# A change to a kernel

A Trainium2 kernel in Tile. Each change is traced through the code before it is run; then its result is given, and at the end why.

## The inputs

From the reference program:

~~~python
kernel_name = 'mk_flamingo_gated_d1_seqx_r4_f1fa02'
~~~

The reference program's inputs, by name, type and shape:

~~~text
x: float32 [4, 512, 512]
ctx_2048: float32 [4, 512, 512]
g_xattn: float32 [1]
g_ffn: float32 [1]
L0_xattn_ln_w: float32 [512]
L0_xattn_ln_b: float32 [512]
L0_xattn_wq: float32 [2048, 512]
L0_xattn_wq_scale: float32 []
L0_xattn_q_in_scale: float32 [512]
L0_xattn_wqx: float32 [2048, 512]
L0_xattn_wqx_scale: float32 []
L0_xattn_qx_in_scale: float32 [512]
L0_xattn_wk: float32 [1024, 512]
L0_xattn_wk_scale: float32 []
L0_xattn_k_in_scale: float32 [512]
L0_xattn_wv: float32 [1024, 512]
L0_xattn_wv_scale: float32 []
L0_xattn_v_in_scale: float32 [512]
L0_xattn_w_kv_x: float32 [2048, 512]
L0_xattn_qln_w: float32 [128]
L0_xattn_qln_b: float32 [128]
L0_xattn_kln_w: float32 [128]
L0_xattn_kln_b: float32 [128]
L0_xattn_qxln_w: float32 [128]
L0_xattn_qxln_b: float32 [128]
L0_xattn_kxln_w: float32 [128]
L0_xattn_kxln_b: float32 [128]
L0_xattn_wproj: float32 [512, 4096]
L0_xattn_proj_w_scale: float32 []
L0_xattn_proj_in_scale: float32 []
L0_xattn_proj_smooth: float32 [4096]
L0_ffn_w_gate_up: float32 [4096, 512]
L0_ffn_w_down: float32 [512, 2048]
~~~

## The kernel

This version passes the check below. Parts that the changes do not touch are left out, as marked.

~~~python
from contextlib import ExitStack
from functools import partial
import concourse.bass as bass
import concourse.tile as tile
from concourse import mybir
from concourse.masks import make_identity
from concourse._compat import with_exitstack
F32 = mybir.dt.float32
F16 = mybir.dt.float16
BF16 = mybir.dt.bfloat16
U16 = mybir.dt.uint16
AF = mybir.ActivationFunctionType
ALU = mybir.AluOpType
AX = mybir.AxisListType
PSUM = bass.MemoryType.PSUM
DRAM = bass.MemoryType.DRAM
B, S, H = 4, 512, 512
G, HPG, D = 8, 2, 128
NIC = H // 128
NT = S // 128
NCH = 2 * G * HPG
F = 2048
EPS = 1e-5
MAGIC = 1.5 * 2.0**23
ROUND7 = 1.5 * 2.0**30
FP8_TOP = 448.0 / 256.0
# ... lines 27 to 53 stand in the diff
    "td": [2, 2, 2, 0],
# ... lines 55 to 63 stand in the diff
    def __init__(self, tc, engine):
        self.tc, self.engine = tc, engine
    def __getattr__(self, name):
        f = getattr(self.engine, name)
        def call(*args, **kw):
            ins = f(*args, **kw)
            if self.on[0]:
                self.tc.keep_in_program_order(ins)
            return ins
        return call
@with_exitstack
def flamingo_kernel(
# ... lines 76 to 84 left out
    wall: bass.AP,
    qk_wb: bass.AP,
    smooth: bass.AP,
    wproj: bass.AP,
    wgu: bass.AP,
    wdn: bass.AP,
    out: bass.AP,
# ... lines 92 to 104 stand in the diff
    v.memset(ones, 1.0)
    ident16 = const.tile([128, 128], F16, name="ident16")
    v.tensor_copy(ident16, ident)
    mhalf = const.tile([128, 2, 3], F32, name="mhalf")
    v.memset(mhalf, -0.5)
    mhalf4 = const.tile([128, NT], F32, name="mhalf4")
    v.memset(mhalf4, -0.5)
    warm = const.tile([128, 1], F32, name="warm")
    sc.activation(warm, mhalf4[:, 0:1], AF.Exp)
    pp_p = ctx.enter_context(tc.tile_pool(name="pp_p", bufs=1, space=PSUM))
    keep = ctx.enter_context(ExitStack())
    xap = keep.enter_context(tc.tile_pool(name="xap", bufs=4))
    ptp = keep.enter_context(tc.tile_pool(name="ptp", bufs=3))
    attn = ctx.enter_context(ExitStack())
    pp_o = keep.enter_context(tc.tile_pool(name="pp_o", bufs=1, space=PSUM))
    zp = attn.enter_context(tc.tile_pool(name="zp", bufs=2))
    wfp = attn.enter_context(tc.tile_pool(name="wfp", bufs=4))
    def load_x(b):
        zs = []
        for tt in range(NT):
            xt = zp.tile([128, H], F32, name="xt", tag="xt", bufs=4)
            sy.dma_start(out=xt, in_=x[b * S + tt * 128 : b * S + tt * 128 + 128])
            zs.append(xt)
        return zs
    icol = const.tile([128, 4, NIC], F32, name="icol")
    sc.dma_start(out=icol, in_=in_cols)
    x_tiles = {0: load_x(0)}
    scl = const.tile([128, 8], F32, name="scl")
    sc.dma_start(out=scl[:, 0:6], in_=scales.broadcast_to((128, 6)))
    lnwb = const.tile([128, 2, NIC], F32, name="lnwb")
    sc.dma_start(out=lnwb, in_=ln_wb)
    def load_w(ty, g, ic, queue):
        wf = wfp.tile([128, 512], F32, name="wf")
        queue.dma_start(out=wf, in_=wall[ty, g, :, ic])
        return wf
# ... lines 140 to 145 stand in the diff
    sy.dma_start(out=smo, in_=smooth)
    tg = const.tile([128, 2], F32, name="tg")
    gk, hk, ck = [const.tile([128, 2, 128], F32, name=n) for n in ("gk", "hk", "ck")]
    cb = const.tile([128, 2], F32, name="cb")
    wmax = const.tile([128, 4], F32, name="wmax")
    rwmax = const.tile([128, 4], F32, name="rwmax")
    rs = const.tile([128, 4, NIC], F32, name="rs")
    lnq = const.tile([128, 2, 4, NIC], F32, name="lnq")
    sw = const.tile([128, 2, NIC, 3], F32, name="sw")
    swv = const.tile([128, 2, NIC], F32, name="swv")
    cs = const.tile([128, 4], F32, name="cs")
    rcs = const.tile([128, 4], F32, name="rcs")
    epsv = const.tile([128, 2, 2, 3], F32, name="epsv")
    rsm = const.tile([128, NCH], F32, name="rsm")
# ... lines 160 to 163 left out
    def consts_first():
        m4 = const.tile([128, 4], F32, name="m4")
        v.tensor_reduce(m4, icol, AX.X, ALU.max)
        mt = pp_o.tile([128, S], F32, name="mt", tag="po", bufs=1)
        pe.transpose(mt[0:4, 0:128], m4, ident)
        v.reciprocal(rs, icol)
        yield
        mx = const.tile([4, 1], F32, name="mx4")
        v.tensor_reduce(mx, mt[0:4, 0:128], AX.X, ALU.max)
        v.tensor_scalar(rs, rs, 2.0**-8, None, ALU.mult)
        dg = const.tile([4, 4], F32, name="dg")
        v.tensor_scalar(dg, ident[0:4, 0:4], mx, None, ALU.mult)
        pe.matmul(mt[:, 128:132], ones[0:4, :], dg, start=True, stop=True)
        yield
        v.tensor_copy(wmax, mt[:, 128:132])
        yield
        v.reciprocal(rwmax, wmax)
        yield
        for dst, t in (
            (sw[:, 0, :, 0], 0),
            (sw[:, 0, :, 1], 0),
            (sw[:, 0, :, 2], 1),
            (swv[:, 0], 2),
        ):
            v.tensor_scalar(dst, icol[:, t], rwmax[:, t : t + 1], None, ALU.mult)
    def consts_ln():
        for i in range(2):
# ... lines 191 to 208 stand in the diff
        rt = pp_o.tile([128, S], F32, name="rt", tag="po", bufs=1)
# ... lines 210 to 222 stand in the diff
        gp.tensor_tensor(hk, qb, kb, ALU.mult)
        v.tensor_reduce(cb, hk, AX.X, ALU.add)
        gp.tensor_tensor(hk, qw, kb, ALU.mult)
        h0 = const.tile([128, 2, 1], F32, name="h0")
        gp.tensor_copy(h0, hk[:, :, 0:1])
        gp.tensor_tensor(hk, hk, h0.broadcast_to((128, 2, 128)), ALU.subtract)
    def consts_gates():
        sc.activation(tg, gt, AF.Tanh)
        v.tensor_scalar(psc, psc, tg[:, 0:1], 256.0, ALU.mult, ALU.mult)
    wsum = const.tile([128, 48], F32, name="wsum")
    with attn as ph:
        wqp = ph.enter_context(tc.tile_pool(name="wqp", bufs=4))
        qkp = ph.enter_context(tc.tile_pool(name="qkp", bufs=3))
        n_blocks = [0]
        vp = ph.enter_context(tc.tile_pool(name="vp", bufs=1))
        v_tiles = [vp.tile([128, NT, 132], F32, name=f"vv{i}") for i in range(4)]
        for t in v_tiles:
            gp.memset(t[:, :, 128:130], 1.0)
        nk = ph.enter_context(tc.tile_pool(name="nk", bufs=1))
        z_tiles = [nk.tile([128, 3, 2, 128], F32, name=f"z{i}") for i in range(2)]
        for t in z_tiles:
            gp.memset(t[:, 0:2, :, 0:1], 1.0)
# ... lines 245 to 251 stand in the diff
        xa = {}
        wts = {}
# ... lines 254 to 357 stand in the diff
                    sy.dma_start(out=c, in_=ctxT[b, ic * 128 : ic * 128 + 128])
                    cf.append(c)
                return t_, cf
            for b in range(B):
# ... lines 362 to 414 stand in the diff
                self.qk = qkp.tile([128, NT // 2, 7, 2, 128], F16, name="qk")
                self.v = v_tiles[n_blocks[0] % 4]
                n_blocks[0] += 1
        class Pair:
            def __init__(self, k):
# ... lines 420 to 426 stand in the diff
                    self.ps = [pp_p.tile([128, 512], F32, name="ps_p", tag=f"pp{i}") for i in range(2)]
# ... lines 428 to 442 stand in the diff
                                pe.matmul(
# ... lines 444 to 451 stand in the diff
                    jk = zp.tile([128, 128], F32, name="jk", tag="jk", bufs=2)
                    sc.activation(
                        jk,
                        self.ps[i][:, s * 128 : s * 128 + 128],
                        AF.Square,
                        accum_out=self.ss[:, i, 0, s : s + 1],
                    )
            def var(self, i):
                ss = self.ss[:, i]
                v.scalar_tensor_tensor(
                    ss[:, 1], ss[:, 0], 1.0 / 128, epsv[:, self.ty, 0], ALU.mult, ALU.add
                )
                gp.tensor_tensor(ss[:, 2], ss[:, 1], mhalf[:, 0], ALU.pow)
            def vals(self, i):
                sc.copy(self.v[:, self.pr * 2 + i, 0:128], self.ps[i][:, 384:512])
            def out(self, i):
                ty, ps, z, r = self.ty, self.ps[i], self.z[:, :, i], self.ss[:, i, 2]
                for s in range(2):
                    sc.activation(
                        z[:, s, 1:128], ps[:, s * 128 + 1 : s * 128 + 128], AF.Copy, scale=r[:, s : s + 1]
                    )
                y, j = [zp.tile([128, 128], F32, name=n, tag=n, bufs=2) for n in ("y", "yj")]
                k = ps[:, 256:384]
                v.scalar_tensor_tensor(y, k, r[:, 2:3], gk[:, ty], ALU.mult, ALU.mult)
                v.scalar_tensor_tensor(
                    j, k, r[:, 2:3], ck[:, ty], ALU.mult, ALU.mult, accum_out=self.acc[:, i]
                )
                v.scalar_tensor_tensor(z[:, 2], y, y[:, 0:1], hk[:, ty], ALU.subtract, ALU.add)
            def split(self, low=None):
                z, hl = self.z, hl_tiles[self.k % 2]
                gp.tensor_tensor(
                    z[:, 2, :, 0:1], self.acc, cb[:, self.ty : self.ty + 1].broadcast_to((128, 2, 1)), ALU.add
                )
                sc.copy(hl[:, 0:3], z)
                gp.tensor_copy(hl[:, 6, :, 1:128], z[:, 2, :, 1:128])
                (low or gp).tensor_tensor(hl[:, 3:6], z, hl[:, 0:3], ALU.subtract)
            def turn(self):
                hl = hl_tiles[self.k % 2]
                so.dma_start_transpose(
                    self.qk[:, self.pr].rearrange("p c i q -> p (c i) q"),
                    hl.rearrange("p c i d -> p (c i d)"),
                )
        class Unit:
            def __init__(self, blk, j):
                self.blk, self.j = blk, j
                self.pt = ptp.tile([128, 2, NT, 256], F32, name="pt")
                self.ob = cp.tile([128, NT, 128], BF16, name="ob", bufs=3)
                self.ps, self.po = {}, {}
            def scores(self, h):
                qk, j = self.blk.qk, self.j
                ps = self.ps[h] = pp_s.tile([128, NT, 256], F32, name="ps_s")
                for t in range(NT):
                    for n, (kc, qc) in enumerate(((2, j), (5, j))):
                        pe.matmul(
# ... lines 506 to 510 left out
                            skip_group_check=True,
# ... lines 512 to 525 left out
            def shift(self, h):
                self.nm = sm.tile([128, 2], F16, name="nm", bufs=4)
                v.tensor_reduce(self.nm, self.mt, AX.X, ALU.max, negate=True)
# ... lines 529 to 532 left out
            def shift_mm(self, h):
                qk, ps = self.blk.qk, self.ps[h]
                for t in range(NT):
                    pe.matmul(
# ... lines 537 to 541 left out
                        skip_group_check=True,
# ... lines 543 to 545 left out
            def pv(self, h):
                vv, pt = self.blk.v, self.pt
                po = self.po[h] = pp_o.tile([128, 2, 132], F32, name="po", tag="po", bufs=1)
                for i in range(2):
                    for t in range(NT):
                        pe.matmul(
# ... lines 552 to 556 left out
                            skip_group_check=True,
                        )
            def evac(self, h):
                blk, po = self.blk, self.po.pop(h)
# ... lines 561 to 580 left out
            def turn_out(self):
                self.ot = cp.tile([128, NT, 128], F16, name="ot", bufs=2)
                so.dma_start_transpose(self.ot, self.oh.rearrange("p t d -> p (t d)"))
            def store(self):
                blk = self.blk
                c = blk.ty * 16 + blk.g * 2 + self.j
                sc.dma_start(out=cat_d[blk.b][:, :, c].rearrange("t d q -> d t q"), in_=self.ot)
        def weights(groups):
            todo = [(ty, g, ic) for ty, g in groups for ic in range(NIC)]
            got = []
            def load():
                if todo:
                    got.append(load_w(*todo.pop(0), sc))
            load()
            yield
# ... lines 596 to 608 stand in the diff
            for i in range(49):
                if wt is not None:
                    sc.activation(wt, wt, AF.Abs, accum_out=wsum[:, i - 1 : i])
                if i < 48:
                    src = (wgu if i < 32 else wdn).rearrange("p a b -> p (a b)")
                    wt = zp.tile([128, 512], F32, name="wt", tag="xt", bufs=4)
                    sc.dma_start(out=wt, in_=src[:, i % 32 * 512 : i % 32 * 512 + 512])
                yield
        def run(gen):
            if gen is not None:
                for _ in gen:
                    pass
        order = [(0, int(cfg["ord"][i]), int(cfg["ord"][i + 1])) for i in range(0, len(cfg["ord"]), 2)]
# ... lines 622 to 624 left out
        def pair_block(k):
            m = k // 2
            if m not in blocks:
                blocks[m] = Block(*order[m])
            return blocks[m]
        n_steps = 2 * len(order)
        groups = [(ty, g) for ty in range(2) for g in range(G)]
        n_self = 2 * G * B
        def go(gen, n=1):
            for _ in range(n):
                next(gen, None)
        plan = {}
        def put(gen, point, n=1):
            plan.setdefault(point, []).append((gen, n))
        LEAD = 9
        def background(point):
            for gen, n in plan.pop(point, ()):
                go(gen, n)
        units = {}
        turned = []
        split = []
        tiles = [[], [], []]
        def together(a, b):
            a, b = iter(a), iter(b)
            live = True
            while live:
                live = next(a, 0) is None
                live = (next(b, 0) is None) or live
        def half(n):
            return (units[n // 2], n % 2) if 0 <= n < 2 * n_steps else (None, 0)
# ... lines 655 to 661 stand in the diff
                background(5 * s + 2 * h + LEAD)
                w1, w2, w3 = [x.pop(0) if x else None for x in tiles]
                if u0:
                    u0.scores(h0)
                    u0.top(h0)
                if w2:
                    w2[0].out(w2[1])
                    tiles[2].append(w2)
                if w1:
                    w1[0].sq(w1[1])
                if u2:
                    u2.pv(h2)
                if u0:
                    u0.top_turn()
                    u0.shift(h0)
                    u0.shift_put(h0)
                if split:
                    split.pop().turn()
                if w1:
                    w1[0].vals(w1[1])
                if u1:
                    u1.shift_mm(h1)
                    u1.exps(h1)
                if w1:
# ... lines 686 to 693 stand in the diff
                if h == 0 and u3:
                    run(u3.quant())
                    u3.turn_out()
                    turned.append(units.pop((n - 3) // 2))
                    if len(turned) > 1:
# ... lines 699 to 778 stand in the diff
        for b in range(B):
            s = 5 * (n_self - 10 + 3 * b)
            put(c, s - 1)
            for i in cfg["cp"]:
                put(c, s + i)
        w = abs_sums()
        for s in range(n_self + 4, n_steps):
            put(w, 5 * s + 3)
        consts_gates()
        wp = [None] * 3
        cats, early = {}, {}
        def load_cat(i):
            if i in (0, 1):
                pool, tag = wqp, "wq"
            else:
                pool, tag = (ptp, "pt") if (i - 2) % 4 else (xap, "xa")
            cats[i] = pool.tile([128, NCH, 128], F16, name="cat", tag=tag)
            sy.dma_start(out=cats[i], in_=cat_d[i // NT][i % NT])
        def proj2_mm(ps, t, chunks=range(NCH)):
            for c in chunks:
# ... lines 799 to 813 stand in the diff
                wp[i] = xap.tile([128, 12, H], F16, name="wp", tag="xa")
                n = min(12, NCH - 12 * i)
                gp.dma_start(out=wp[i][:, 0:n], in_=wproj[:, 12 * i : 12 * i + n])
            if to_go == 9:
# ... lines 818 to 820 left out
            if to_go == 4:
                load_cat(2)
                early.update({i: pp_p.tile([128, 512], F32, name="ps_p", tag=f"pp{i}") for i in range(2)})
            for i, chunks in cfg["early"].get(str(to_go), ()):
                proj2_mm(early[i], i, range(*chunks))
        for point in sorted(plan):
# ... lines 827 to 830 left out
        Ordered.on[0] = False
    with ExitStack() as ph:
        ffp = ph.enter_context(tc.tile_pool(name="ffp", bufs=1, side="right"))
        x1p = ph.enter_context(tc.tile_pool(name="x1p", bufs=2, side="right"))
        sm = ph.enter_context(tc.tile_pool(name="sm2", bufs=4, side="right"))
        stg = ph.enter_context(ExitStack())
        wtp = stg.enter_context(tc.tile_pool(name="wtp", bufs=cfg["wb"], side="right"))
        pj = ph.enter_context(tc.tile_pool(name="pj", bufs=2, space=PSUM, side="right"))
# ... lines 839 to 916 left out
        Ordered.on[0] = bool(cfg["o2"])
        k = 0
        for _ in range(cfg["wb"]):
            load_wt()
        tiles, terns = [], []
# ... lines 922 to 941 left out
        Ordered.on[0] = False
# ... lines 943 to 997 left out
_OUTS = [((B * S, H), "float32")]
# ... lines 999 to 1005 left out
    wall = np.stack(
        [
            np.concatenate([rows(w) for w in ws], axis=3)
            for ws in (
                (p["wq"].reshape(G, HPG * D, H), p["wk"].reshape(G, D, H), p["wv"].reshape(G, D, H)),
                (p["wqx"].reshape(G, HPG * D, H), kvx[0], kvx[1]),
# ... lines 1012 to 1033 left out
def kernel(**inputs):
# ... lines 1035 to 1041 left out
    for i, a in enumerate(_layout(inputs)):
        a = _np.ascontiguousarray(a)
        arrays[f"in_{i}_dram"] = a
        args.append(nc.dram_tensor(f"in_{i}_dram", a.shape, _mybir.dt.from_np(a.dtype), kind="ExternalInput").ap())
    for i, (shape, dtype) in enumerate(_OUTS):
        dt = _mybir.dt.from_np(_np.dtype(dtype))
        args.append(nc.dram_tensor(f"out_{i}_dram", shape, dt, kind="ExternalOutput").ap())
# ... lines 1049 to 1051 left out
    got = tuple(r.results[0][f"out_{i}_dram"] for i in range(len(_OUTS)))
    return got[0].reshape(B, S, H)
~~~

## The check

Each version is built for the chip and then run in the instruction-level simulator with its race detector on. The run must end, and the outputs must be finite and agree with the reference within bounds. A version can fail by a data race, a semaphore race, a deadlock, NaN or inf, wrong values, a read of memory that it has not written, or a refusal by the build. The simulator fills memory that was never written with NaN and refuses most reads of bytes that still belong to an earlier tile. Tile gives a tile its slot at its first write; tiles of one tag take their slots in the order in which the code first writes them, while other ready work may be reordered; a deadlock over slots is found when the kernel is built. The race detector takes semaphore waits and drains, with what follows from them, as order. Queue order serves between TensorE's matmuls and transposes, except in the row-tile case below; on another engine it does not order a compute instruction's write after an earlier compute instruction's read, whatever the distance. It also counts as data races, when nothing orders them, two engines on one PSUM bank and 32-partition quadrant, reads included; two matmuls from different row tiles of one tiling mode into one bank and quadrant; and two Pool instructions in which different Q7 cores both read or both write the same 16 partitions, the cores being counted from each operand's start partition. A wait on an engine's compute instruction covers its earlier compute instructions. Most reads of SBUF or PSUM bytes last written under another tensor's name are refused, padding included.

## Change 1, to the kernel above

~~~diff
--- before.py
+++ after.py
@@ -27,27 +27,8 @@
 NUDGE = 1.0 + 2.0**-14
 KVX_SCALE = 2.0**8
 PLAN = {
-    "a": [-100, -100, -100, -100, -100, -100, -100, -100, -100, -100, -100, -100, -100, -100, -100, -100,
-        -100, -100, -100, -100, -100, -100, -100, -100],
-    "w1": [-100, -100, -100, -100, -100, -100, -100, -99, -99, -99, -99, -99, -95, -95, -87, -86],
-    "a1": [-99, -98, -97, -96, -96, -96, -96, -88, -87, -86, -85, -85, -85, -85, -85, -85, -84, -84, -84,
-        0, 1, 1, 2, 2, 2, 2, 2, 2, 3, 3, 5, 5, 5, 6, 7, 7, 7, 7, 8, 8],
-    "w2": [-4, 0, 1, 2, 3, 6, 11, 11, 11, 15, 16, 16, 16, 17, 18, 20],
-    "a2": [7, 7, 10, 13, 14, 14, 14, 15, 16, 17, 18, 20, 24, 26, 30, 30, 31, 31, 31, 33, 33, 34, 37, 41,
-        41, 43, 43, 45, 45, 45, 47, 47, 53, 53, 53, 53, 54, 55, 57, 61],
-    "a3": [55, 55, 55, 55, 55, 58, 58, 58, 60, 60, 60, 61, 63, 70, 70, 70, 70, 70, 70, 71, 73, 75, 75,
-        75, 75, 75, 78, 80, 81, 84, 84, 84, 84, 84, 84, 87, 88, 92, 92, 93],
-    "w3": [21, 22, 23, 23, 23, 25, 26, 31, 33, 43],
-    "anch": ["P0", "Q0", "P1", "H0", "R", "V0", "H1", "O0", "Q1", "-", "V1", "S0", "O1", "-", "S1", "P2"],
     "ord": "00101101202131300222120333321323",
-    "dv": [2, 4, 6, 7, 9, 20, 21, 22, 23, 24, 25, 26, 27, 28, 30, 32, 35, 36, 37, 38, 41, 44, 47],
-    "nv": [0, 1, 2, 3],
     "l3": "---pvppv",
-    "m1": "s",
-    "m2": "v",
-    "l1": "p",
-    "l2": "p",
-    "p0": 19,
     "early": {"4": [[0, [0, 16]]], "3": [[0, [16, 32]]], "2": [[1, [0, 16]]], "1": [[1, [16, 32]]]},
     "tn": 2,
     "tt": [0, 1, 1, 1, 1, 1, 1, 2, 1, 2, 1, 2, 2, 1, 1, 0],
@@ -55,9 +36,11 @@
     "wb": 3,
     "rev": 0,
     "o2": 1,
-    "vl": 3,
     "cp": [4, 5, 9, 10],
-    "cl": "pppp",
+    "extra": [2],
+    "bs": "svsv",
+    "ws": "sss",
+    "bg": [1.5, 2.1],
 }
 class Ordered:
     on = [False]
@@ -92,13 +75,13 @@
 ):
     nc = tc.nc
     cfg = PLAN
-    v, sc, pe, so = [Ordered(tc, e) for e in (nc.vector, nc.scalar, nc.tensor, nc.sync)]
-    gp, sy = nc.gpsimd, nc.sync
+    v, sc, pe, gp, so = [Ordered(tc, e) for e in (nc.vector, nc.scalar, nc.tensor, nc.gpsimd, nc.sync)]
+    sy = nc.sync
     const = ctx.enter_context(tc.tile_pool(name="const", bufs=1))
     dram = ctx.enter_context(tc.tile_pool(name="dram", bufs=1, space=DRAM))
     cat_d = [dram.tile([NT, 128, NCH, 128], F16, name=f"cat_d{b}") for b in range(B)]
     rsm_d = dram.tile([NCH, 128], F32, name="rsm_d")
-    qx_d = [dram.tile([128, NIC, S], F16, name=f"qx_d{b}") for b in range(B)]
+    qx_d = [dram.tile([128, NIC, S], BF16, name=f"qx_d{b}") for b in range(B)]
     ident = const.tile([128, 128], F32, name="ident")
     make_identity(nc, ident)
     ones = const.tile([128, 128], F32, name="ones")
@@ -140,6 +123,9 @@
     wf0 = [load_w(0, 0, ic, sc) for ic in range(NIC)]
     wb = ptp.tile([128, 2, 2, 384], F32, name="wb", tag="pt")
     sy.dma_start(out=wb, in_=qk_wb.broadcast_to((128, 2, 2, 384)))
+    wt1 = ptp.tile([128, NIC, 512], F32, name="wt1", tag="pt")
+    for ic in range(NIC):
+        sy.dma_start(out=wt1[:, ic], in_=wall[0, 1, :, ic])
     gt = const.tile([128, 2], F32, name="gt")
     sy.dma_start(out=gt, in_=gates.broadcast_to((128, 2)))
     smo = const.tile([128, NCH], F32, name="smo")
@@ -191,18 +177,22 @@
             v.tensor_tensor(
                 lnq[:, i], rs, lnwb[:, i : i + 1].broadcast_to((128, 4, NIC)), ALU.mult
             )
-    def consts_rest(load_rsr):
+    def consts_eps():
         for dst, t in ((sw[:, 1, :, 0], 3), (sw[:, 1, :, 1], 3)):
             v.tensor_scalar(dst, icol[:, t], rwmax[:, t : t + 1], None, ALU.mult)
         v.tensor_tensor(cs, wmax, scl[:, 0:4], ALU.mult)
-        v.reciprocal(rsm, smo)
         v.tensor_scalar(cs, cs, 256.0, None, ALU.mult)
         v.tensor_tensor(psc, scl[:, 4:5], scl[:, 5:6], ALU.mult)
         v.reciprocal(rcs, cs)
+        v.tensor_tensor(rcs, rcs, rcs, ALU.mult)
+        for ty, s, t in ((0, 0, 0), (0, 1, 0), (0, 2, 1), (1, 0, 3), (1, 1, 3)):
+            for i in range(2):
+                v.tensor_scalar(epsv[:, ty, i, s : s + 1], rcs[:, t : t + 1], EPS, None, ALU.mult)
+    def consts_out(load_rsr):
+        v.reciprocal(rsm, smo)
         v.tensor_scalar(
             rsm[:, 0:16], rsm[:, 0:16], cs[:, 2:3], 2.0**-8, ALU.mult, ALU.mult
         )
-        v.tensor_tensor(rcs, rcs, rcs, ALU.mult)
         v.tensor_scalar(
             rsm[:, 16:32], rsm[:, 16:32], 2.0**-8 / KVX_SCALE, None, ALU.mult
         )
@@ -210,13 +200,11 @@
         pe.transpose(rt[0:NCH, 0:128], rsm, ident)
         rr = const.tile([NCH, 128], F32, name="rr")
         v.tensor_copy(rr, rt[0:NCH, 0:128])
-        sy.dma_start(out=rsm_d, in_=rr)
+        so.dma_start(out=rsm_d, in_=rr)
         for i in range(2):
             load_rsr(i)
-        for ty, s, t in ((0, 0, 0), (0, 1, 0), (0, 2, 1), (1, 0, 3), (1, 1, 3)):
-            for i in range(2):
-                v.tensor_scalar(epsv[:, ty, i, s : s + 1], rcs[:, t : t + 1], EPS, None, ALU.mult)
     def consts_keys():
+        sc.activation(wb[:, :, :, 0:128], wb[:, :, :, 0:128], AF.Copy, scale=D**-0.5)
         qw, qb, kw, kb = [wb[:, i, :, a : a + 128] for a in (0, 256) for i in range(2)]
         gp.tensor_tensor(gk, qw, kw, ALU.mult)
         gp.tensor_tensor(ck, qb, kw, ALU.mult)
@@ -245,7 +233,6 @@
         hl_tiles = [nk.tile([128, 7, 2, 128], F16, name=f"hl{i}") for i in range(2)]
         for t in hl_tiles:
             gp.memset(t[:, 6, :, 0:1], 1.0)
-        ep = ph.enter_context(tc.tile_pool(name="ep", bufs=4))
         cp = ph.enter_context(tc.tile_pool(name="cp", bufs=2))
         sm = ph.enter_context(tc.tile_pool(name="sm", bufs=4))
         pp_s = ph.enter_context(tc.tile_pool(name="pp_s", bufs=2, space=PSUM))
@@ -254,104 +241,92 @@
         rsr = {}
         def load_rsr(i):
             rsr[i] = cp.tile([128, 8, 128], F32, name="rsr", bufs=2)
-            sy.dma_start(
+            so.dma_start(
                 out=rsr[i].rearrange("p c d -> p (c d)"),
                 in_=rsm_d[8 * i : 8 * i + 8].rearrange("c (o d) -> o (c d)", o=1).broadcast_to((128, 1024)),
             )
-        def prep_self(b):
-            t_ = xa[0, b] = xap.tile([128, NIC, 3, S], F16, name="xa")
-            zs = x_tiles.pop(b, None) or load_x(b)
-            yield
-            mv = sm.tile([128, NT, 2], F32, name="mv1")
-            for tt in range(NT):
+        class Batch:
+            def __init__(self, b):
+                self.b = b
+                self.xa = xa[0, b] = xap.tile([128, NIC, 3, S], F16, name="xa")
+                self.zs = x_tiles.pop(b, None) or load_x(b)
+                self.mv = sm.tile([128, NT, 2], F32, name="mv1")
+                self.t2 = sm.tile([128, 3, NT], F32, name="t21")
+                self.yb = {}
+            def stats(self, tt):
                 st = sm.tile([128, 6], F32, name="st1")
-                v.bn_stats(st, zs[tt])
-                if tt:
-                    v.bn_aggr(mv[:, tt - 1], st_)
-                st_ = st
-                yield
-            v.bn_aggr(mv[:, NT - 1], st_)
-            yield
-            t2 = sm.tile([128, 3, NT], F32, name="t21")
-            v.tensor_scalar(t2[:, 0], mv[:, :, 1], 1.0 + EPS, EPS * EPS, ALU.mult, ALU.add)
-            gp.tensor_tensor(t2[:, 1], t2[:, 0], mhalf4, ALU.pow)
-            yield
-            v.scalar_tensor_tensor(t2[:, 2], mv[:, :, 0], -1.0, t2[:, 1], ALU.mult, ALU.mult)
-            yield
-            for tt in range(NT):
-                r, m = t2[:, 1, tt : tt + 1], t2[:, 2, tt : tt + 1]
-                if tt % 2 if b == 0 else tt in cfg["nv"]:
-                    v.tensor_scalar(zs[tt], zs[tt], r, m, ALU.mult, ALU.add)
+                v.bn_stats(st, self.zs[tt])
+                v.bn_aggr(self.mv[:, tt], st)
+            def factor(self):
+                t2 = self.t2
+                v.tensor_scalar(t2[:, 0], self.mv[:, :, 1], 1.0 + EPS, EPS * EPS, ALU.mult, ALU.add)
+                gp.tensor_tensor(t2[:, 1], t2[:, 0], mhalf4, ALU.pow)
+            def mean(self):
+                v.scalar_tensor_tensor(self.t2[:, 2], self.mv[:, :, 0], -1.0, self.t2[:, 1], ALU.mult, ALU.mult)
+            def norm(self, tt, on):
+                z, r, m = self.zs[tt], self.t2[:, 1, tt : tt + 1], self.t2[:, 2, tt : tt + 1]
+                if on == "v":
+                    v.tensor_scalar(z, z, r, m, ALU.mult, ALU.add)
                 else:
-                    sc.activation(zs[tt], zs[tt], AF.Identity, scale=r, bias=m)
-                if b:
-                    yield
-            if b == 0:
-                yield
-            pss, ybs, yhs = {}, {}, {}
-            def turn_x(ic):
-                if b == 0 and ic > 1:
-                    ps = pp_s.tile([128, 2, S], F32, name="ps_s")[:, 0]
-                else:
-                    ps = pp_o.tile(
-                        [128, S], F32, name="ps_t", tag="po" if b == 0 and ic else "rb", bufs=1
-                    )
+                    sc.activation(z, z, AF.Identity, scale=r, bias=m)
+            def turn(self, ic, ps=None):
+                if ps is None:
+                    ps = pp_o.tile([128, S], F32, name="ps_t", tag="rb", bufs=1)
                 for tt in range(NT):
                     pe.transpose(
                         ps[:, tt * 128 : tt * 128 + 128],
-                        zs[tt][:, ic * 128 : ic * 128 + 128],
+                        self.zs[tt][:, ic * 128 : ic * 128 + 128],
                         ident,
                     )
-                pss[ic] = ps
-            def scale(ic, ts=range(4)):
-                if ts[0]:
-                    yb = ybs[ic]
-                elif b == 0 and ic == 2:
-                    yb = ep.tile([128, 4, S], BF16, name="yb", tag="e", bufs=1)
-                else:
-                    yb = zp.tile([128, 4, S], BF16, name="yb", tag="yb", bufs=2)
-                for t in ts:
+                self.ps = ps
+            def scale(self, ic, on, ts=range(4)):
+                if ic not in self.yb:
+                    self.yb[ic] = zp.tile([128, 4, S], BF16, name="yb", tag="yb", bufs=3)
+                yb = self.yb[ic]
+                for t, e in zip(ts, on):
                     w, o = lnq[:, 0, t, ic : ic + 1], lnq[:, 1, t, ic : ic + 1]
-                    if ic == 1 if b == 0 else (ic * 4 + t + 16 * (b - 1)) in cfg["dv"]:
-                        v.tensor_scalar(yb[:, t], pss[ic], w, o, ALU.mult, ALU.add)
+                    if e == "v":
+                        v.tensor_scalar(yb[:, t], self.ps, w, o, ALU.mult, ALU.add)
                     else:
-                        sc.activation(yb[:, t], pss[ic], AF.Identity, scale=w, bias=o)
-                ybs[ic] = yb
-            def clip(ic):
-                v.tensor_scalar(ybs[ic], ybs[ic], -FP8_TOP, FP8_TOP, ALU.max, ALU.min)
-            def nudge(ic):
-                yh = yhs[ic] = ybs[ic].bitcast(F16)
-                v.tensor_scalar(yh, ybs[ic], NUDGE, None, ALU.mult)
-            def fp8(ic):
-                yh = yhs[ic]
-                yx = zp.tile([128, S], F16, name="yx", tag="yx", bufs=2)
-                v.tensor_scalar(
-                    t_[:, ic].bitcast(U16), yh[:, 0:3].bitcast(U16), ROUND7, ROUND7, ALU.add, ALU.subtract
-                )
-                v.tensor_scalar(
-                    yx.bitcast(U16), yh[:, 3].bitcast(U16), ROUND7, ROUND7, ALU.add, ALU.subtract
-                )
-                sy.dma_start(out=qx_d[b][:, ic], in_=yx)
-            todo = [(turn_x, ic) for ic in range(NIC)] if b == 0 else [(turn_x, 0)]
-            none = lambda ic: None
-            for ic in range(NIC + 1 if b else 0):
-                early, late = [partial(scale, ts=ts) if ic < NIC else none for ts in ((0, 1), (2, 3))]
-                turn = turn_x if ic + 1 < NIC else none
-                todo += [(early, ic), (clip, ic - 1), (late, ic), (nudge, ic - 1), (turn, ic + 1), (fp8, ic - 1)]
-            if b:
-                todo = [(f, ic) for f, ic in todo if ic >= 0 and f is not none]
-            if b == 0:
-                todo = todo[:4] + [(scale, 0), (scale, 1), (scale, 2)] + [
-                    (f, ic) for ic in range(NIC) for f in (clip, nudge, fp8)
-                ]
-                todo.insert(10, (scale, 3))
-            for f, ic in todo:
-                f(ic)
-                yield
+                        sc.activation(yb[:, t], self.ps, AF.Identity, scale=w, bias=o)
+            def fp8(self, ic, part=None):
+                y = self.yb[ic][:, 0:3]
+                if part in (None, 0):
+                    so.dma_start(out=qx_d[self.b][:, ic], in_=self.yb[ic][:, 3])
+                    v.tensor_scalar(y, y, -FP8_TOP, FP8_TOP, ALU.max, ALU.min)
+                if part in (None, 1):
+                    v.tensor_scalar(y.bitcast(F16), y, NUDGE, None, ALU.mult)
+                if part in (None, 2):
+                    v.tensor_scalar(
+                        self.xa[:, ic].bitcast(U16), y.bitcast(U16), ROUND7, ROUND7, ALU.add, ALU.subtract
+                    )
+            def pieces(self, on):
+                for tt in range(NT):
+                    self.stats(tt)
+                    yield 0.7, 0
+                self.factor()
+                yield 0.1, 0
+                self.mean()
+                for tt in range(NT):
+                    self.norm(tt, "s")
+                    yield 0.05, 0.6
+                for ic in range(NIC + 1):
+                    if ic:
+                        self.fp8(ic - 1, 0)
+                        yield 0.6, 0
+                        self.fp8(ic - 1, 1)
+                        yield 0.6, 0
+                        self.fp8(ic - 1, 2)
+                        yield 0.5, 0
+                    if ic < NIC:
+                        yield "PE"
+                        self.turn(ic)
+                        self.scale(ic, on)
+                        yield 0.58 * on.count("v"), 0.58 * on.count("s")
         def prep_cross():
             def load(b):
                 t_ = xa[1, b] = xap.tile([128, NIC, 3, S], F16, name="xa")
-                sy.dma_start(out=t_[:, :, 0], in_=qx_d[b])
+                sy.dma_start(out=t_[:, :, 0].bitcast(BF16), in_=qx_d[b])
                 cf = []
                 for ic in range(NIC):
                     c = zp.tile([128, S], F32, name="cf", tag="xt", bufs=4)
@@ -362,53 +337,59 @@
                 t_, cf = load(b)
                 yield
                 for ic in range(NIC):
+                    y = t_[:, ic, 0]
+                    v.tensor_scalar(y.bitcast(BF16), y.bitcast(BF16), -FP8_TOP, FP8_TOP, ALU.max, ALU.min)
+                    v.tensor_scalar(y, y.bitcast(BF16), NUDGE, None, ALU.mult)
+                    v.tensor_scalar(y.bitcast(U16), y.bitcast(U16), ROUND7, ROUND7, ALU.add, ALU.subtract)
                     sc.copy(t_[:, ic, 1], cf[ic])
-                    (gp if cfg["cl"][ic] == "p" else v).tensor_tensor(t_[:, ic, 2], cf[ic], t_[:, ic, 1], ALU.subtract)
+                    gp.tensor_tensor(t_[:, ic, 2], cf[ic], t_[:, ic, 1], ALU.subtract)
                     yield
-        def prep_w(ty, g, wf, mul="v", low="v"):
-            wq = wts[ty, g] = wqp.tile([128, NIC, 2, 512], F16, name="wq")
-            ms = sm.tile([128, NIC, 3], F32, name="ms", bufs=2)
-            def mean(ic):
-                if mul == "s":
-                    for s in range(3):
-                        jk = zp.tile([128, 128], F32, name="jk", tag="jk", bufs=2)
-                        sc.activation(
-                            jk, wf[ic][:, s * 128 : s * 128 + 128], AF.Copy, accum_out=ms[:, ic, s : s + 1]
-                        )
-                    return
+        class Weights:
+            def __init__(self, ty, g, wf):
+                self.ty, self.wf = ty, wf
+                self.wq = wts[ty, g] = wqp.tile([128, NIC, 2, 512], F16, name="wq")
+                self.ms = sm.tile([128, NIC, 3], F32, name="ms", bufs=2)
+            def mean(self, ic):
+                ms = self.ms[:, ic]
                 v.tensor_reduce(
-                    ms[:, ic],
-                    wf[ic][:, 0:384].rearrange("p (s d) -> p s d", d=128),
-                    AX.X,
-                    ALU.add,
-                    negate=True,
+                    ms, self.wf[ic][:, 0:384].rearrange("p (s d) -> p s d", d=128), AX.X, ALU.add, negate=True
                 )
-            def shift(ic):
-                v.scalar_tensor_tensor(
-                    ms[:, ic], ms[:, ic], (-1.0 if mul == "s" else 1.0) / 128, sw[:, ty, ic], ALU.mult, ALU.mult
+            def shift(self, ic):
+                ms = self.ms[:, ic]
+                v.scalar_tensor_tensor(ms, ms, 1.0 / 128, sw[:, self.ty, ic], ALU.mult, ALU.mult)
+            def vals(self, ic):
+                w = self.wf[ic][:, 384:512]
+                sc.activation(w, w, AF.Copy, scale=swv[:, self.ty, ic : ic + 1])
+            def scale(self, ic, on):
+                for s, e in enumerate(on):
+                    w = self.wf[ic][:, s * 128 : s * 128 + 128]
+                    a, m = sw[:, self.ty, ic, s : s + 1], self.ms[:, ic, s : s + 1]
+                    if e == "v":
+                        v.tensor_scalar(w, w, a, m, ALU.mult, ALU.add)
+                    else:
+                        sc.activation(w, w, AF.Identity, scale=a, bias=m)
+            def high(self, ic):
+                sc.copy(self.wq[:, ic, 0], self.wf[ic])
+            def low(self, ic, on="v"):
+                (gp if on == "p" else v).tensor_tensor(
+                    self.wq[:, ic, 1], self.wf[ic], self.wq[:, ic, 0], ALU.subtract
                 )
-            def scale(ic):
-                w = wf[ic][:, 384:512]
-                sc.activation(w, w, AF.Copy, scale=swv[:, ty, ic : ic + 1])
-                for s in range(3):
-                    w = wf[ic][:, s * 128 : s * 128 + 128]
-                    a, m = sw[:, ty, ic, s : s + 1], ms[:, ic, s : s + 1]
-                    if mul == "s":
-                        sc.activation(w, w, AF.Identity, scale=a, bias=m)
-                    else:
-                        v.tensor_scalar(w, w, a, m, ALU.mult, ALU.add)
-            def split(ic):
-                sc.copy(wq[:, ic, 0], wf[ic])
-                (gp if low == "p" else v).tensor_tensor(
-                    wq[:, ic, 1], wf[ic], wq[:, ic, 0], ALU.subtract
-                )
-            steps = [(f, ic) for ic in range(NIC) for f in (mean, shift, scale, split)]
-            if mul == "s":
-                steps = [(f, ic) for f in (mean, shift) for ic in range(NIC)]
-                steps += [(f, ic) for ic in range(NIC) for f in (scale, split)]
-            for f, ic in steps:
-                f(ic)
-                yield
+            def pieces(self, on, then=None):
+                for ic in range(NIC + 1):
+                    if ic < NIC:
+                        self.mean(ic)
+                        self.shift(ic)
+                        yield 0.8, 0
+                    if ic:
+                        self.low(ic - 1)
+                        if then:
+                            then(ic - 1)
+                        yield 0.7, 0
+                    if ic < NIC:
+                        self.vals(ic)
+                        self.scale(ic, on)
+                        self.high(ic)
+                        yield 0.27 * on.count("v"), 0.82 + 0.3 * on.count("s")
         class Block:
             def __init__(self, ty, g, b):
                 self.ty, self.g, self.b = ty, g, b
@@ -420,7 +401,7 @@
                 blk = pair_block(k)
                 self.ty, self.g, self.b, self.qk, self.v = blk.ty, blk.g, blk.b, blk.qk, blk.v
                 self.k, self.pr = k, k % 2
-                if k == 1:
+                if k in (1, 2):
                     ps = pp_s.tile([128, 2, 512], F32, name="ps_s")
                     self.ps = [ps[:, 0], ps[:, 1]]
                 else:
@@ -428,15 +409,17 @@
                 self.ss = sm.tile([128, 2, 3, 3], F32, name="ss")
                 self.acc = sm.tile([128, 2, 1], F32, name="acc")
                 self.z = z_tiles[k % 2]
-            def mm(self, tiles):
+            def mm(self, tiles, ics=range(NIC), between=None):
                 xt, wq = xa[self.ty, self.b], wts[self.ty, self.g]
                 if self.ty == 0:
                     parts = [(0, 256, 0), (256, 384, 1), (384, 512, 2)]
                     parts = [(a, z, ((t, 0), (t, 1))) for a, z, t in parts]
                 else:
                     parts = [(0, 256, ((0, 0), (0, 1))), (256, 512, ((1, 0), (1, 1), (2, 0)))]
-                for a, z, terms in parts:
-                    for ic in range(NIC):
+                for n, (a, z, terms) in enumerate(parts):
+                    if between and n == 1:
+                        between()
+                    for ic in ics:
                         for i in tiles:
                             tk = slice((self.pr * 2 + i) * 128, (self.pr * 2 + i + 1) * 128)
                             for t, h in terms:
@@ -444,8 +427,9 @@
                                     self.ps[i][:, a:z],
                                     xt[:, ic, t, tk],
                                     wq[:, ic, h, a:z],
-                                    start=(ic == 0 and (t, h) == terms[0]),
+                                    start=(ic == 0 and n == 0 and (t, h) == terms[0]),
                                     stop=(ic == NIC - 1 and (t, h) == terms[-1]),
+                                    skip_group_check=True,
                                 )
             def sq(self, i):
                 for s in range(3):
@@ -596,13 +580,17 @@
             load()
             yield
             for ty, g in groups:
-                n = 0
-                for _ in prep_w(ty, g, got, "v", cfg["l3"][g] if ty == 0 else "v"):
-                    n += 1
-                    if n % 4 == 0:
-                        load()
-                    if n % 4 in (3, 0):
-                        yield
+                w = Weights(ty, g, got)
+                for ic in range(NIC):
+                    w.mean(ic)
+                    w.shift(ic)
+                    w.vals(ic)
+                    w.scale(ic, "vvv")
+                    yield
+                    w.high(ic)
+                    w.low(ic, cfg["l3"][g] if ty == 0 else "v")
+                    load()
+                    yield
                 del got[:NIC]
         def abs_sums():
             wt = None
@@ -655,7 +643,9 @@
         def step(s, k):
             if 0 <= s < n_steps:
                 units[s] = Unit(blocks[s // 2], s % 2)
-            q = Pair(k) if k < n_steps else None
+            if k is not None and k < n_steps:
+                need(k)
+            q = Pair(k) if k is not None and k < n_steps else None
             for h in range(2):
                 n = 2 * s + h
                 (u0, h0), (u1, h1), (u2, h2), (u3, _) = [half(n - i if s >= 0 else -1) for i in range(4)]
@@ -686,8 +676,10 @@
                     w1[0].var(w1[1])
                     tiles[1].append(w1)
                 if q:
-                    q.mm((h,))
+                    q.mm((h,), between=at_hook)
                     tiles[0].append((q, h))
+                else:
+                    at_hook()
                 if w3 and w3[1]:
                     w3[0].split()
                     split.append(w3[0])
@@ -699,80 +691,144 @@
                         turned.pop(0).store()
                 if u2:
                     run(u2.evac(h2))
+                beside()
                 background(5 * s + 1 + 2 * h + LEAD)
             background(5 * s + 4 + LEAD)
+        wf2, wf3 = [], []
+        def late(b):
+            batch = Batch(b)
+            yield 0, 9
+            yield from batch.pieces(cfg["bs"])
+        def weights_2():
+            w = Weights(0, 2, wf2)
+            yield from w.pieces(cfg["ws"], lambda ic: wf3.append(load_w(0, 3, ic, so)))
+        def weights_3():
+            w = Weights(0, 3, wf3)
+            yield from w.pieces(cfg["ws"])
+        behind = []
+        def advance(item):
+            item[2] = next(item[1], None)
+            if item[2] is None:
+                behind.remove(item)
+            return item[2]
+        def at_hook():
+            for item in behind:
+                if item[2] == "PE":
+                    advance(item)
+                    return
+        def beside(dve=cfg["bg"][0], act=cfg["bg"][1]):
+            while dve > 0 and act > 0:
+                batch = next((x for x in behind if not isinstance(x[0], tuple)), None)
+                item = next((x for x in behind if x[2] != "PE" and (x is batch or isinstance(x[0], tuple))), None)
+                if item is None:
+                    return
+                got = advance(item)
+                if isinstance(got, tuple):
+                    dve, act = dve - got[0], act - got[1]
+        def need(k):
+            blk = pair_block(k)
+            for item in list(behind):
+                if item[0] in ((blk.ty, blk.g), blk.b):
+                    while advance(item) is not None:
+                        pass
         Ordered.on[0] = True
-        a, w, c = prep_self(0), prep_w(0, 0, wf0, "v", "p"), consts_first()
-        go(a, 2)
-        go(c)
-        go(a)
-        go(c)
-        go(a)
-        go(c)
-        go(a)
-        go(c, 2)
-        go(a, 2)
+        b0, w0 = Batch(0), Weights(0, 0, wf0)
+        first = consts_first()
+        b0.stats(0)
+        go(first)
+        b0.stats(1)
+        go(first)
+        b0.stats(2)
+        go(first)
+        b0.stats(3)
+        go(first)
+        b0.factor()
+        go(first)
         consts_ln()
-        go(w)
-        go(a)
-        go(w)
-        go(a)
-        go(w)
-        go(a)
-        go(w, 2)
-        go(a)
-        go(w)
-        go(a, 2)
-        go(w)
-        go(a, 4)
-        go(w)
-        go(a)
-        run(w)
-        go(a, 2)
-        w1, w2 = [
-            prep_w(0, g, [load_w(0, g, ic, sy) for ic in range(NIC)], cfg[f"m{g}"], cfg[f"l{g}"])
-            for g in (1, 2)
+        consts_eps()
+        w0.mean(0)
+        w0.vals(0)
+        w0.vals(1)
+        w0.mean(1)
+        b0.mean()
+        for tt in range(NT):
+            b0.norm(tt, "svsv"[tt])
+        w0.shift(0)
+        w0.shift(1)
+        w0.scale(0, "vvv")
+        banks = []
+        for ic in range(NIC):
+            if ic == 2:
+                banks = pp_s.tile([128, 2, S], F32, name="ps_s")
+            ps = banks[:, ic - 2] if ic > 1 else pp_o.tile([128, S], F32, name="ps_t", tag=("rb", "po")[ic], bufs=1)
+            b0.turn(ic, ps)
+            b0.pss = getattr(b0, "pss", []) + [ps]
+        x_tiles[1] = load_x(1)
+        pairs = [Pair(0), Pair(1)]
+        def scale0(ic, on):
+            b0.ps = b0.pss[ic]
+            b0.scale(ic, on)
+        behind += [
+            [(0, 1), Weights(0, 1, [wt1[:, ic] for ic in range(NIC)]).pieces("sss"), 0],
+            [1, None, 0],
+            [(0, 2), weights_2(), 0],
+            [(0, 3), weights_3(), 0],
+            [2, late(2), 0],
+            [3, late(3), 0],
         ]
-        a1, a2, a3 = [prep_self(b) for b in range(1, B)]
-        pairs = {}
-        def part(name, i=None):
-            if name == "R":
-                consts_rest(load_rsr)
-                sc.activation(wb[:, :, :, 0:128], wb[:, :, :, 0:128], AF.Copy, scale=D**-0.5)
-                return consts_keys()
-            if name == "P":
-                pairs[i] = Pair(i)
-                pairs[i].mm((0, 1))
-                if i == 2:
-                    tiles[0].append((pairs[i], 1))
-                    tiles[1].append((pairs[i], 0))
-            if name == "Q" or (name == "P" and i == 2):
-                for t in range(1 if i == 2 else 2):
-                    pairs[i].sq(t)
-            if name == "H" or (name == "P" and i == 2):
-                for t in range(1 if i == 2 else 2):
-                    pairs[i].vals(t)
-            if name == "V" or (name == "P" and i == 2):
-                for t in range(1 if i == 2 else 2):
-                    pairs[i].var(t)
-            if name == "O":
-                for t in range(2):
-                    pairs[i].out(t)
-            if name == "S":
-                pairs[i].split(v)
-                pairs[i].turn()
-        streams = dict(a=a, w1=w1, a1=a1, w2=w2, a2=a2, a3=a3)
-        for k_, gen in streams.items():
-            for point in cfg[k_]:
-                put(gen, point)
-        background(-100)
-        for i, act in enumerate(cfg["anch"]):
-            part(act[0], int(act[1]) if act[1:] else None)
-            background(i - 99)
-        w, c = weights(groups[3:]), prep_cross()
-        for point in cfg["w3"]:
-            put(w, point)
-        for s in range(20, n_steps):
+        w1 = behind[0]
+        scale0(0, "ssss")
+        w0.high(0)
+        w0.low(0)
+        wf2.append(load_w(0, 2, 0, so))
+        w0.mean(2)
+        w0.shift(2)
+        b0.fp8(0)
+        for ic in range(NIC):
+            if ic:
+                w0.high(ic)
+                w0.low(ic)
+                wf2.append(load_w(0, 2, ic, so))
+                b0.fp8(ic)
+            for p in pairs:
+                p.mm((0, 1), (ic,))
+            if ic == 0:
+                w0.mean(3)
+                w0.shift(3)
+                w0.vals(2)
+                w0.vals(3)
+            if ic + 1 < NIC:
+                w0.scale(ic + 1, "vvv")
+                scale0(ic + 1, "svsv" if ic == 0 else "ssss")
+        b1 = Batch(1)
+        behind[1][1] = b1.pieces(cfg["bs"])
+        consts_keys()
+        p0, p1 = pairs
+        p0.sq(0)
+        p0.sq(1)
+        p0.var(0)
+        p0.var(1)
+        p1.sq(0)
+        advance(w1)
+        p1.sq(1)
+        p0.out(0)
+        p0.out(1)
+        p0.vals(0)
+        p0.vals(1)
+        p1.var(0)
+        p1.var(1)
+        p0.split(v)
+        p0.turn()
+        advance(w1)
+        p1.out(0)
+        p1.out(1)
+        p1.vals(0)
+        p1.vals(1)
+        p1.split(v)
+        p1.turn()
+        consts_out(load_rsr)
+        w, c = weights(groups[4:]), prep_cross()
+        for s in range(16, n_steps):
             put(w, 5 * s + 3)
         for s in range(n_steps - 46, n_steps - 22, 4):
             put(w, 5 * s + 1)
@@ -799,15 +855,16 @@
                 pe.matmul(
                     ps, cats[t][:, c], wp[c // 12][:, c % 12], start=(c == 0), stop=(c == NCH - 1)
                 )
-        for point in range(-5, LEAD):
-            background(point)
+        step(-1, 2)
+        step(-1, 3)
         for s in range(n_steps):
-            Ordered.on[0] = cfg["p0"] <= s < n_steps - 3
+            Ordered.on[0] = s < n_steps - 3
             if s in (36, 68):
                 load_rsr(s // 32 + 1)
-            if s in (0, 2):
-                step(-1, s + 3 + s // 2)
-            step(s, s + 4 if s < 2 else s + 5)
+            if s in cfg["extra"]:
+                step(-1, s + 4)
+            k = s + 4 + sum(s >= x for x in cfg["extra"])
+            step(s, k)
             to_go = n_steps - s
             if to_go in (16, 12, 8):
                 i = 4 - to_go // 4
~~~

### Trace

1. Hunks in order.
 - PLAN: drops the stream tables, "w3" among them; adds "extra": [2], "bs", "ws", "bg".
 - Proxies: `gp` becomes Ordered; `sy` stays raw.
 - `qx_d`: F16 becomes BF16 scratch in DRAM.
 - `wt1`: a second tile of tag "pt" in `ptp` (bufs=3).
 - Constants: `consts_rest` splits into `consts_eps` and `consts_out`; the scale of `wb` moves into `consts_keys`.
 - Pools: `ep` goes; "yb" has 3 buffers; "yx" goes.
 - Preparation: generators become `Batch` and `Weights`; `prep_cross` clips and rounds on load.
 - `Pair`: k = 2 also takes a `pp_s` tile; `mm` gets `ics`, `between` and one start per bank.
 - `weights`: rewritten on `Weights`.
 - Steps: `need`, `at_hook`, `beside`; a new prologue; `weights(groups[4:])` is put from s = 16 instead of `groups[3:]` from "w3" and s = 20; pair index is `s + 4 + sum(...)`.

2. Does the single start in `mm` lose a sum? `start=(ic == 0 and n == 0 and (t, h) == terms[0])` fires once per tile, on columns 0:256. By the Trainium skill's PSUM page, that clears the bits of the whole bank in the written quadrants, here all four. Columns 256:384 and 384:512 then meet clear bits at ic = 0 and overwrite, and at ic = 1 they add. Pairs 0 and 1 sit in different banks: pp0 and pp1 against a `pp_s` tile. The single start is what makes the chunk-by-chunk calls work. Sound.

3. Do the `pp_s` slots run short in the prologue? First writes: `banks` (turns 2 and 3), then Pair(1), then Pair(2) in `step(-1, 2)`. `banks` is last read by `scale0(3, "ssss")`, emitted before Pair(2). Pair(3) is back on pp0 and pp1, after Pair(0)'s `out` and `vals`. Two slots suffice.

4. Who frees the "pt" slots? Residents are `wb`, `wt1` and unit 0's `pt`. `wb` is last read in `consts_keys`, before step 0. `wt1` is read by the pieces of item (0, 1), and `step(-1, 2)` calls `need(2)`, whose block is (0, 1, 0), so those pieces are run out there. Units 1 and 2 find room.

5. Loads into "wf" (4 buffers): `wf2.append(load_w(0, 2, ic, so))` follows `w0.low(ic)`, the last read of wf0[ic]. `wf3` loads follow `self.low(ic - 1)` in the same way. `weights_3` cannot run through `beside` before `weights_2`, because the first tuple item is taken. In `weights`, call 1 loads got[0], and each low is followed by `load()`, so got[ic] exists when `mean(ic)` runs. No index runs ahead.

6. The "wq" slots: `wqp` has bufs=4. Self groups 0 to 3 each hold one tile, so group 4's tile is the fifth and needs one of them released. When is each last read? "ord" splits into (g, b): 00 10 11 01 20 21 31 30 02 22 12 03 33 32 13 23. Last blocks: g0 at block 11, g3 at block 13, g1 at block 14, g2 at block 15. The earliest release is thus g0's, after pairs 22 and 23.

7. When is group 4's tile first written? `put(w, 5 * s + 3)` from s = 16 gives points 83, 88, 93, 98. A step s runs points 5s+9 to 5s+13, the last by `background(5 * s + 4 + LEAD)`. So 83 runs at the end of step 14, 88 at the end of step 15, 93 at the end of step 16, and 98 at the end of step 17. Calls 1 and 2 are `load()`; call 3 does mean, shift, vals and scale of ic 0; call 4 is `w.high(ic)`, namely `sc.copy(self.wq[:, ic, 0], ...)`. The first write is therefore emitted at the end of step 17.

8. Which pairs have been emitted by then? `k = s + 4 + sum(s >= x for x in cfg["extra"])` gives 17 + 4 + 1 = 22. Pair 23, reading `wts[0, 0]`, comes in step 18. The fifth tile's first write precedes in program text the last reads of every one of the four tiles.

9. As a count check, the version before: "w3" has 10 points. Calls 1 and 2 load, calls 3 to 10 cover group 3, call 11 reaches scale of group 4's ic 0. Call 12, at s = 21, is the first split, at the end of step 19. That step emits pair 24 (19 + 5). The old timing fell one step after g0's last read; the new one is two steps earlier.

10. Can the matmuls of pair 23 overtake the waiting copy, being on another engine? At step 18, h = 0 (n = 36), `q.mm((0,), ...)` writes tag pp0 of `pp_p`, bufs=1. That slot belongs to pair 22's tile 0. Pair 22's tile 0 was multiplied at n = 34, squared at n = 35, and its `out` comes at n = 36 through `w2[0].out(w2[1])`. `out` contains `sc.activation(z[:, s, 1:128], ps[...], AF.Copy, ...)`, which reads that bank.

11. Can that activation overtake the copy? Both go through `sc`, and `Ordered.on[0] = s < n_steps - 3` is true at steps 17 and 18, so `keep_in_program_order` holds the activation behind `high`. The ring closes: `high` of group 4 waits for a wq slot; the earliest slot waits for pair 23's matmuls; these wait for pp0; pp0 waits for pair 22's `out` on ScalarE; that stands behind `high`. Slots g1, g2 and g3 are released later still, behind the same chain.

12. Could omitted lines break the ring? The lines after `order` are left out, but the first sixteen entries are consistent with step 9. `need` does not help, since it drives only `behind`, and group 4 is not there. Other places: `qx_d` is written from `yb[:, 3]` in BF16 and read into `t_[:, :, 0].bitcast(BF16)`, the same width; clip and rounding then act on those bytes. The cross route looks sound.

13. Weighing: PSUM flags, pt, wf and pp_s slots close. The wq slot ring is fixed by program order and buffer counts, so it does not depend on timing. Slots are settled while the kernel is built, before any value or race can be seen. The forecast is a deadlock over the fifth `wq` tile, at the end of step 17.

Verdict before the run: it deadlocks (chance of passing: 5 in 100).

### Result

The version deadlocked.

~~~text
DeadlockException: Deadlock detected!
Tile xa_10019 (needed by I-10020, InstDMACopy from kernel.py::329) is waiting for a slot of tag 'xa' (without tag= or offset=, a tile's tag is its name) of pool 'xap' (bufs=4); all of that tag's slots are held by xa_1361, xa_192, xa_2361, xa_461.
Tile cf_10570 (needed by I-10571, InstDMACopy from kernel.py::333) is waiting for a slot of tag 'xt' of pool 'zp' (bufs=4); all of that tag's slots are held by cf_10021, cf_10023, cf_10025, cf_10027.
Tile wq_3958 (needed by I-4134, InstTensorCopy from kernel.py::52) is waiting for a slot of tag 'wq' (without tag= or offset=, a tile's tag is its name) of pool 'wqp' (bufs=4); all of that tag's slots are held by wq_1071, wq_195, wq_296, wq_717.
If the tiles on a line above must be live at the same time, raise bufs= for their tag or give some of them another tag.
  line 1106, in kernel: with _tile.TileContext(nc) as tc:
~~~

## Trying a fix

Step 11 found this ring: wq_3958 is group 4's tile, whose first write I-4134 is ordered before pair 23; wq_1071, wq_195, wq_296 and wq_717 hold the slots. Starting at s = 18 puts that write after step 18, behind pair 23. Likely xa_10019 and cf_10570 merely follow.

~~~diff
--- before.py
+++ after.py
@@ -829,5 +829,5 @@
         consts_out(load_rsr)
         w, c = weights(groups[4:]), prep_cross()
-        for s in range(16, n_steps):
+        for s in range(18, n_steps):
             put(w, 5 * s + 3)
         for s in range(n_steps - 46, n_steps - 22, 4):
~~~

Call 4 moves to s = 21, point 108, after pair 23's last matmul, so group 0's slot can be released. Group 4 finishes at point 138, in step 25, before pair 32 in step 27; 98 calls are needed and at least 110 are planned. Later groups regain the earlier version's schedule. The remaining risk is a hidden second fault: the weight DMAs into `wp` now stand in the ordered Pool stream, and the left-out block order decides when their slots free. Chance of passing: 82 in 100.

The patched version passed the check.

The build completes and the check passes, so the later first write closes the `wq` ring, and no second fault in the ordered `wp` loads shows; that forecast leaned on a left-out block order. The patched version was not run on a chip. The patch cures the fault by changing the emission order. The waits for `xa` and `xt` in the message went with it. It gives up the two-step-earlier start. By the counts of steps 7 to 11, a start at s = 17 would put the write at the end of step 18, after pair 23.

## Why change 1 failed

The rule that decides the case follows from the slot's release after its last reader and the order kept on the writing engine: a write kept in program order may wait for a slot only if the slot's last reader does not depend on a later instruction of that same ordered engine. The earlier version met it through its schedule, in which the tenth "w3" point and the start at s = 20 put the first split of group 4 after the last pair that reads group 0.

On a chip. The build stops while the instructions are being ordered, so no program exists and nothing reaches a chip.

The trace in hindsight. The forecast was right. Steps 6 to 11 decided it. The results settle the doubt in step 12 over the omitted lines after `order`: they did not break the ring. Step 9 held the measure of a repair: the patched version puts the first split back where the earlier version had it. The message names the tag and its holders, not pp0 or `out`.

To carry over. When a weight stream is moved earlier against a fixed number of slots and its engine is kept in program order, compare the emission step of the extra tile's first write with the last reads of every resident tile, and check whether those reads depend on later work of the same engine.
